# A change to a kernel

A Trainium2 kernel in raw Bass. Each change is traced through the code before it is run; then its result is given, and at the end why.

## The inputs

From the reference program:

~~~python
kernel_name = 'mk_seq_preln_d1_jaxref_r4_5f5f25'
~~~

The reference program's inputs, by name, type and shape:

~~~text
L0_attn_x: float32 [4, 512, 512]
L0_attn_W_in: float32 [2048, 512]
L0_attn_conv_w: float32 [1024, 1, 4]
L0_attn_conv_b: float32 [1024]
L0_attn_W_out: float32 [512, 1024]
L0_attn_W_mlp1: float32 [2048, 512]
L0_attn_W_mlp2: float32 [512, 2048]
L0_ffn_gate_w: float32 [16, 512]
L0_ffn_gate_b: float32 [16]
L0_ffn_w1: float32 [16, 352, 512]
L0_ffn_b1: float32 [16, 352]
L0_ffn_w2: float32 [16, 512, 352]
L0_ffn_b2: float32 [16, 512]
L0_ffn_w3: float32 [16, 352, 512]
L0_ffn_b3: float32 [16, 352]
L0_ffn_ws1: float32 [704, 512]
L0_ffn_bs1: float32 [704]
L0_ffn_ws2: float32 [512, 704]
L0_ffn_bs2: float32 [512]
L0_ffn_ws3: float32 [704, 512]
L0_ffn_bs3: float32 [704]
~~~

## The kernel

This version passes the check below. Parts that the changes do not touch are left out, as marked.

~~~python
from contextlib import ExitStack
import concourse.bass as bass
from concourse import mybir
F32 = mybir.dt.float32
F16 = mybir.dt.float16
I32 = mybir.dt.int32
U32 = mybir.dt.uint32
ALU = mybir.AluOpType
ACT = mybir.ActivationFunctionType
AX = mybir.AxisListType
P = 128
D = 512
KD = D // P
T = 2048
NB = 4
TB = T // NB
NT = TB // P
TAPS = 4
E = 16
TOP = 6
HE = 352
SHARED = 2
NTS = 3
SLOT = NTS * P
MAX_SLOTS = -(-T // SLOT)
N_SLOTS = (TOP * T + E * (SLOT - 1)) // SLOT
PER = 3
SHARED_UNITS = (3, 3)
WS = 64.0
# ... lines 30 to 32 left out
MIX, MLP, SHARED = range(3)
UP = 2 * KD * P
COLS = {MIX: UP + D, MLP: UP + 2 * D, SHARED: UP + D}
WCOLS = 4 * COLS[MLP]
# ... lines 37 to 42 stand in the diff
EARLY_ADDS = 2
TAIL_ADDS = 7
def plan():
    per = {(MIX, 0): 4, (MIX, 1): 4, (MLP, 0): 4, (MLP, 1): 4, (SHARED, 0): SHARED_UNITS[0],
           (SHARED, 1): SHARED_UNITS[1]}
    units = [(ph, g, b, c, c == n - 1) for (ph, g), n in per.items() for b in range(NB) for c in range(n)]
    at = {u[:4]: n for n, u in enumerate(units)}
    ahead = at[SHARED, 1, 0, 0]
    before, after = ({n: [] for n in range(ahead + 2)} for _ in range(2))
# ... lines 52 to 66 left out
    for b in range(NB):
        last = at[MIX, 1, b, 3]
        after[last + 2].append(("squares", 1, b))
        after[last + 2].append(("scale", 1, b))
        before[last + 5].append(("T", 1, b, 0))
        before[last + 6].append(("T", 1, b, 1))
        after[at[MLP, 0, b, 1]].append(("X", b))
        last = at[MLP, 1, b, 3]
        before[last + 2].insert(0, ("final", b))
# ... lines 76 to 82 stand in the diff
    for j, u in enumerate((51, 54, 57)):
        after[u].append(("split", 16 + j))
    first = 16 + SHARED_UNITS[0]
    for n, u in enumerate((ahead - 4, ahead - 3, ahead - 2, ahead - 1)):
        after[u].append(("split", first + n))
    def down(n):
        return [("D", n), ("evac", n)] if units[n][4] else [("D", n)]
    steps = [("stats", 0), ("center", 0), ("squares", 0, 0), ("scale", 0, 0), ("split", 0)]
# ... lines 91 to 100 left out
    places = [i for i, step in enumerate(tail) if step == "adds"]
    first, total = EARLY_ADDS * PER * (N_SLOTS - 1 - EARLY_FROM), TOP * T // P
    for n, i in reversed(list(enumerate(places))):
        tail[i:i + 1] = [("C", m) for m in range(first + TAIL_ADDS * n, min(first + TAIL_ADDS * (n + 1), total))]
    assert first + TAIL_ADDS * len(places) >= total
    return units, ahead, steps, tail
def layer(nc, x, w_mix, w_mlp, w_shared, w_moe, conv, gate_w, gate_b, out_bias, out):
# ... lines 108 to 113 stand in the diff
    tail_items = [s for s in tail if s[0] in ("U", "RU")]
    item_of.update({s: N_ITEMS + SLOT_ITEMS * N_LOOP + n for n, s in enumerate(tail_items)})
    N_SPLITS = 16 + SHARED_UNITS[0]
    R_UNITS = PER * N_SLOTS
# ... lines 118 to 125 left out
    N_MIX, N_MLP = (sum(unit[0] == kind for unit in units) for kind in (MIX, MLP))
# ... lines 127 to 130 left out
    R0 = N_AHEAD - N_MLP
    f_rows = nc.dram_tensor("f_rows", [T, D], F32, kind="Internal").ap()
    y_rows = nc.dram_tensor("y_rows", [N_SLOTS * SLOT, D], F32, kind="Internal").ap()
    token_at = nc.dram_tensor("token_at", [E * T, 1], I32, kind="Internal").ap()
    slot_dram = nc.dram_tensor("slot_dram", [P, 2], I32, kind="Internal").ap()
    with ExitStack() as ctx:
        def sb(name, shape, dt=F32):
            return ctx.enter_context(nc.sbuf_tensor(name, shape, dt))
        def sem(name):
            return ctx.enter_context(nc.semaphore(name))
        weights = sb("weights", [P, 2, 2, WCOLS], F16)
        xt = sb("xt", [P, NB, 2, KD, TB], F16)
        acc = sb("acc", [P, NB, NT, D])
        staged = sb("staged", [P, 2, COLS[MLP]])
        hidden = sb("hidden", [P, HSLOTS, 2, 2, TB], F16)
        rows = sb("rows", [P, 2, NT, D])
# ... lines 147 to 149 left out
        sil = sb("sil", [P, 2, TB])
        h32 = sb("h32", [P, TB])
        xpad = sb("xpad", [P, 2, TAPS - 1 + TB + 1])
        ident = sb("ident", [P, P])
# ... lines 154 to 158 left out
        gate16 = sb("gate16", [P, 2, KD, E], F16)
        gbias = sb("gbias", [P, E])
        score = sb("score", [P, NT, E])
        prob = sb("prob", [P, NT, E])
        biased = sb("biased", [P, NT, E + 2])
# ... lines 164 to 170 stand in the diff
        mask = sb("mask", [P, NT, E])
        mask16 = sb("mask16", [P, NT, E], F16)
        prior16 = sb("prior16", [P, NT + 1, E], F16)
# ... lines 174 to 183 left out
        shift = sb("shift", [P, E])
# ... lines 185 to 194 left out
        slot_row = sb("slot_row", [1, 2 * P], I32)
        tokens = sb("tokens", [P, E * T // P + MAX_SLOTS * NTS - T // P], I32)
        tokens_now = sb("tokens_now", [P, 2, NTS], I32)
        ring = ctx.enter_context(nc.psum_tensor("ring", [P, 4, TB], F32))
        downs = ctx.enter_context(nc.psum_tensor("downs", [P, NT, D], F32))
        w_loaded = [sem(f"w_loaded{i}") for i in range(2)]
# ... lines 201 to 203 left out
        const_loaded = sem("const_loaded")
        stored = sem("stored")
        table_set = sem("table_set")
        slot_stored = sem("slot_stored")
        slot_loaded = sem("slot_loaded")
        tokens_loaded = sem("tokens_loaded")
        out_stored = sem("out_stored")
        ident_ready = sem("ident_ready")
# ... lines 212 to 228 left out
        freed = sem("freed")
# ... lines 230 to 237 left out
        cw_ready = sem("cw_ready")
# ... lines 239 to 243 left out
        acc_added = sem("acc_added")
        dve_step = sem("dve_step")
        def got(n):
# ... lines 247 to 253 stand in the diff
            if w < 16:
                ph = (MIX, MLP)[w // 8]
                return w // 4 % 2, w % 4, COLS[ph]
            if w < N_SPLITS:
                return 0, w - 16, COLS[SHARED]
# ... lines 259 to 286 left out
        def _(sp):
            def load_x(b):
                sp.dma_start(xin, x[b * TB:(b + 1) * TB, :].rearrange("(t p) d -> p t d", p=P)).then_inc(x_loaded, 16)
            def load_w(w, source):
                if w >= 2:
                    sp.wait_ge(w_ready, w - 1)
# ... lines 293 to 299 stand in the diff
                sp.wait_ge(final_ready, b + 1)
                sp.dma_start(f_rows[b * TB:(b + 1) * TB, :].rearrange("(t p) d -> p t d", p=P), nat
                             ).then_inc(stored, 16)
            for w in range(N_SPLITS):
                load_w(w, w_mix[w] if w < 8 else w_mlp[w - 8] if w < 16 else w_shared[w - 16])
                if w in x_after:
                    n = x_after[w]
                    if n <= NB:
                        sp.wait_ge(x_used, n)
                    else:
                        sp.wait_ge(x_added, n - NB)
# ... lines 311 to 313 left out
            sp.wait_ge(slots_ready, 1)
            sp.dma_start(slot_dram, slot_i[:]).then_inc(slot_stored, 16)
            sp.wait_ge(slot_stored, 16)
            sp.dma_start(slot_row[:], slot_dram.rearrange("(a s) q -> a (s q)", a=1)).then_inc(slot_loaded, 16)
            sp.wait_ge(slot_loaded, 16)
            def load_slot(s, par):
                unit = sp.value_load(slot_row[0:1, bass.ds(s * 2 + 1, 1)], min_val=0, max_val=PER * (E - 1))
# ... lines 321 to 330 stand in the diff
                sp.dma_start(dst, yout[:]).then_inc(stored, 16)
            late = 2
            for i in range(late):
                load_slot(i, i % 2)
            with sp.Fori(0, N_SLOTS - 1 - late, 2) as j:
                for i in range(2):
# ... lines 337 to 347 stand in the diff
                    sp.wait_ge(got_used, (TOP - 1) * NB * NT + b * NT + t + 1)
                    r = b * TB + t * P
                    sp.dma_start(out[r:r + P, :], acc[:, b, t, :]).then_inc(out_stored, 16)
            sp.wait_ge(out_stored, 16 * NB * NT)
        @block.gpsimd
        def _(pool):
            pool.memset(ident[:], 0.0).then_inc(pool_step, 1)
            pool.wait_ge(pool_step, 1)
            pool.affine_select(out=ident[:], in_=ident[:], compare_op=ALU.not_equal, fill=1.0, base=0,
                               pattern=[[-1, P]], channel_multiplier=1).then_inc(ident_ready, 1)
# ... lines 358 to 361 left out
            pool.iota(token_no[:], pattern=[[P, NB * NT]], base=0, channel_multiplier=1).then_inc(pool_step, 1)
            pool.iota(first_place[:], pattern=[[T, E]], base=0, channel_multiplier=0,
                      allow_small_or_imprecise_dtypes=True).then_inc(pool_step, 1)
            pool.iota(expert_no[:], pattern=[[1, E]], base=0, channel_multiplier=0,
                      allow_small_or_imprecise_dtypes=True).then_inc(pool_step, 1)
            pool.iota(slot_no[:], pattern=[[0, 1]], base=0, channel_multiplier=1,
# ... lines 368 to 374 stand in the diff
                for t in range(NT):
                    for k in range(TOP):
                        pool.indirect_dma_start(
# ... lines 378 to 388 stand in the diff
                pool.sem_inc(gathering, 1)
                for t in range(NTS):
                    pool.indirect_dma_start(
                        rows[:, par, t, :], None, f_rows,
                        bass.IndirectOffsetOnAxis(ap=tokens_now[:, par, t:t + 1].bitcast(U32), axis=0)
                        ).then_inc(rows_loaded[par], 16)
            def rows_free(j, par):
                pool.wait_ge(filled, j * (2 * SLOT_ITEMS) + (2 * (N_ITEMS + SLOT_ITEMS * (par - 1) + 2) + 2))
            pool.wait_ge(freed, t_item(2, NB - 1, 1) + 1)
            gather(0, 0)
            gather(1, 1)
            late = 3
# ... lines 401 to 407 left out
            for n in range(NB * NT * TOP):
# ... lines 409 to 412 left out
                if n % (NB * NT) == 0:
                    pool.wait_ge(stored, 16 * (NB + FIRST_SLOTS[k]))
# ... lines 415 to 421 left out
        def _(pe):
            def up(slot, buf, base, rows_t, n_tok=TB):
                for m in range(2):
# ... lines 425 to 432 stand in the diff
                    if first and read is not None:
                        pe.wait_ge(acc_added, read[t])
                    for c in range(chunks):
                        w0 = base + UP + c * D
                        for n, (ph, pw) in enumerate(PASSES):
                            mm = pe.matmul(downs[:, t, :], hidden[:, hslot, ph, c, t * P:(t + 1) * P],
# ... lines 439 to 445 stand in the diff
                    pe.wait_ge(freed, item - 1)
                return item % 2
            def transpose_rows(slot, source, h, n_tiles=NT):
                for k in range(2):
                    for t in range(n_tiles):
                        d0 = (2 * h + k) * P
                        tr = pe.transpose(ring[:, 2 * slot + k, t * P:(t + 1) * P], source[:, t, d0:d0 + P], ident[:])
                    tr.then_inc(filled, 1)
            def up_unit(step):
# ... lines 455 to 457 left out
                if g == 0 and c == 0:
                    pe.wait_ge(freed, t_item(ph, b, 1) + 1)
                if b == 0:
# ... lines 461 to 464 left out
                    else:
                        pe.wait_ge(w_ready, N_SPLITS + R_UNITS + c + 1)
# ... lines 467 to 469 left out
            def down_unit(u):
                ph, g, b, c, last = units[u]
                if ph == MLP:
                    pe.wait_ge(freed, item_of[("U", u)] + 1)
# ... lines 474 to 476 left out
                if biased:
                    pe.wait_ge(freed, item_of[("P", b)] + 1)
                down(seq(u) % HSLOTS, 1 + (ph == MLP), *unit_weights(u), c == 0, last,
                     sums_read(run_of[u]) if run_of[u] else None, bias_of=b if biased else None)
            def transpose_slot(t, l, h):
                item = t * (2 * SLOT_ITEMS) + (N_ITEMS + SLOT_ITEMS * l + h)
                pe.wait_ge(freed, item - 1)
                par = (l + 1) % 2
                pe.wait_ge(rows_loaded[par], t * (16 * NTS) + 16 * NTS * ((l + 1) // 2 + 1))
                transpose_rows((N_ITEMS + SLOT_ITEMS * l + h) % 2, rows[:, par], h, NTS)
            def up_slot(t, item, n):
                pe.wait_ge(freed, t * (2 * SLOT_ITEMS) + (item - 1))
                pe.wait_ge(w_ready, t * (2 * PER) + (N_SPLITS + n + 1))
                buf = (n // PER + 1) % 2
                up(item % 2, buf, n % PER * COLS[SHARED],
                   lambda px, k: weights[:, buf, px, XG + k * SLOT:XG + (k + 1) * SLOT], SLOT)
            def down_slot(t, n):
                pe.wait_ge(h_ready, t * (2 * PER) + (R0 + n + 1))
# ... lines 495 to 497 left out
            def walk(order):
                for step in order:
                    kind = step[0]
                    if kind == "T":
                        _, n, b, h = step
                        s = slot_for(item_of[step])
                        if n < 2:
                            pe.wait_ge(nat_ready, NB * n + b + 1)
# ... lines 506 to 512 left out
                    elif kind == "G":
                        b = step[1]
                        s = slot_for(item_of[step])
                        pe.wait_ge(freed, t_item(2, b, 1) + 1)
                        pe.wait_ge(gate_ready, 1)
                        for t in range(NT):
                            for k in range(KD):
                                for n, (px, pw) in enumerate(PASSES):
                                    mm = pe.matmul(ring[:, 2 * s + t // 2, t % 2 * E:(t % 2 + 1) * E],
                                                   xt[:, b, px, k, t * P:(t + 1) * P], gate16[:, pw, k, :],
                                                   start=(k == 0 and n == 0), stop=(k == KD - 1 and n == 2))
                            if t % 2:
                                mm.then_inc(filled, 1)
                    elif kind == "P":
# ... lines 527 to 530 left out
                        pe.matmul(ring[:, 2 * s, 0:NT * E], ones16[:],
                                  prior16[:, 0:NT, :].rearrange("p t e -> p (t e)"),
                                  start=False, stop=True)
                        pe.matmul(ring[:, 2 * s, NT * E:(NT + 1) * E], ones16[:], prior16[:, NT, :],
# ... lines 535 to 541 stand in the diff
                        pe.wait_ge(rows_loaded[0], 16 * NTS)
                        transpose_rows(s, rows[:, 0], step[2], NTS)
                    elif kind == "RU":
                        if step[1] == 0:
                            pe.wait_ge(freed, item_of[("RT", 0, 1)] + 1)
# ... lines 547 to 550 left out
            pe.wait_ge(ident_ready, 1)
# ... lines 552 to 566 left out
        def _(act):
# ... lines 568 to 575 left out
            def centered(src, dst):
# ... lines 577 to 579 left out
                for t in range(NT):
                    ins = act.activation(dst[:, t, :], src[:, t, :], ACT.Identity, scale=small[:, 2, t:t + 1],
                                         bias=small[:, 3, t:t + 1])
# ... lines 583 to 589 left out
            def gated_unit(fill, slot, silu_slot, bias, read, hslot, done, n_tok=TB):
                act.wait_ge(filled, fill)
                act.activation(sil[:, silu_slot, 0:n_tok], ring[:, 2 * slot, 0:n_tok], ACT.Silu, scale=1 / WS,
                               bias=bias).then_inc(silu_ready, 1)
                act.wait_ge(freed, read)
                act.wait_ge(tile_done, done)
                act.activation(hidden[:, hslot, 0, 0, 0:n_tok], tmp[:, silu_slot, 0:n_tok], ACT.Copy,
                               scale=1 / WS).then_inc(h_high, 1)
# ... lines 598 to 618 left out
            def walk(order):
                nonlocal exps
                for step in order:
# ... lines 622 to 642 left out
                    elif kind == "U":
                        u = step[1]
                        ph, g, b, c, _ = units[u]
                        item = item_of[step]
                        s = item % 2
                        if ph == MIX:
# ... lines 649 to 657 left out
                            act.wait_ge(filled, 2 * item + 2)
# ... lines 659 to 662 left out
                            act.wait_ge(freed, item + 1)
# ... lines 664 to 666 left out
                        elif ph == MLP:
                            act.wait_ge(filled, 2 * item + 2)
# ... lines 669 to 676 left out
                    elif kind == "G":
                        exps += 1
                        act.wait_ge(exp_in, exps)
                        act.activation(prob[:], score[:], ACT.Exp).then_inc(exp_done, 1)
# ... lines 681 to 687 left out
                    elif kind == "Revac":
                        copy_slot(N_LOOP // 2, 0)
            def transposed_first(item, h):
                act.wait_ge(filled, 2 * item + 2)
# ... lines 692 to 701 stand in the diff
                    transposed_slot(t, l, 0)
                    transposed_slot(t, l, 1)
                    split_slot(t, n + 6)
# ... lines 705 to 712 left out
        def _(dve):
            steps_done = 0
            roots = 0
            def link(ins):
                nonlocal steps_done
                steps_done += 1
                ins.then_inc(dve_step, 1)
                dve.wait_ge(dve_step, steps_done)
# ... lines 721 to 724 left out
            def split_low(stage, buf, base, cols, high, bias):
                dve.wait_ge(w_high, high)
# ... lines 727 to 729 left out
                dve.scalar_tensor_tensor(out=weights[:, buf, 1, base:base + cols], in0=staged[:, stage, 0:cols],
                                         scalar=WS, in1=weights[:, buf, 0, base:base + cols], op0=ALU.mult,
                                         op1=ALU.subtract).then_inc(w_ready, 1)
            def statistics(src):
                for t in range(NT):
                    ins = dve.bn_stats(stats[:, t, :], src[:, t, :])
                link(ins)
                for t in range(NT):
                    ins = dve.bn_aggr(mv[:, t, :], stats[:, t, :])
                link(ins)
                dve.tensor_scalar(small[:, 0, :], mv[:, :, 1], EPS, None, ALU.add).then_inc(sqrt_in, 1)
            def center():
                root()
                link(dve.reciprocal(small[:, 2, :], small[:, 1, :]))
                dve.scalar_tensor_tensor(out=small[:, 3, :], in0=mv[:, :, 0], scalar=-1.0, in1=small[:, 2, :],
                                         op0=ALU.mult, op1=ALU.mult).then_inc(center_ready, 1)
            def squares(n, b):
                if n or b:
                    before = (n, b - 1) if b else (n - 1, NB - 1)
                    dve.wait_ge(filled, 2 * t_item(*before, 1) + 2)
                for t in range(NT):
                    ins = dve.tensor_tensor_reduce(nat[:, t, :], acc[:, b, t, :], acc[:, b, t, :], 1.0, 0.0, ALU.mult,
                                                   ALU.add, small[:, 0, t:t + 1])
                ins.then_inc(sqrt_in, 1)
            def scale_rows(src):
# ... lines 755 to 757 left out
                for t in range(NT):
                    ins = dve.tensor_scalar(nat[:, t, :], src[:, t, :], small[:, 5, t:t + 1], float(D) ** 0.5,
                                            ALU.mult, ALU.mult)
                ins.then_inc(nat_ready, 1)
            def mixer_unit(u, item):
                cc = 4 * units[u][1] + units[u][3]
                dve.wait_ge(xp_ready, u + 1)
                for tap in range(TAPS - 1):
                    ins = dve.scalar_tensor_tensor(out=tmp[:, u % 2, :], in0=xpad[:, u % 2, tap:tap + TB],
# ... lines 767 to 770 left out
                ins.then_inc(conv_ready, 1)
                dve.wait_ge(conv_silu, u + 1)
                dve.tensor_tensor(h32[:], tmp[:, u % 2, :], sil[:, u % 2, :], ALU.mult).then_inc(freed, 1)
                dve.wait_ge(h_high, u + 1)
                dve.tensor_tensor(hidden[:, u % HSLOTS, 1, 0, :], h32[:], hidden[:, u % HSLOTS, 0, 0, :],
                                  ALU.subtract).then_inc(h_ready, 1)
            def gated_unit(fill, slot, silu_at, silu_slot, bias, hslot, high, n_tok=TB):
# ... lines 778 to 784 stand in the diff
                                         op1=ALU.subtract).then_inc(h_ready, 1)
            def gate(b, item):
                s = item % 2
                dve.wait_ge(filled, 2 * item + 2)
                dve.tensor_scalar(score[:].rearrange("p (a t) e -> p a (t e)", a=2),
                                  ring[:, 2 * s:2 * s + 2, 0:2 * E], 1 / WS, None, ALU.mult).then_inc(freed, 1)
                dve.wait_ge(freed, item + 1)
                link(dve.tensor_reduce(small[:, 0, :], score[:], AX.X, ALU.max))
                dve.tensor_tensor(score[:], score[:], small[:, 0, :].unsqueeze(2).to_broadcast([P, NT, E]),
                                  ALU.subtract).then_inc(exp_in, 1)
# ... lines 795 to 801 left out
                for t in range(NT):
                    ins = dve.max(best[:, t, :], biased[:, t, :])
                link(ins)
                link(dve.memset(best[:, :, TOP:8], FLOOR))
                for t in range(NT):
# ... lines 807 to 813 stand in the diff
                dve.tensor_copy(mask16[:], mask[:])
                for t in range(NT):
                    ins = dve.tensor_tensor(prior16[:, t + 1, :], prior16[:, t, :], mask[:, t, :], ALU.add)
                    if t + 1 < NT:
                        link(ins)
                ins.then_inc(mask_ready, 1)
            def running_sum(src, bufs):
                step = 1
                for n in range(4):
                    dst = bufs[n % 2]
                    dve.tensor_copy(dst[..., 0:step], src[..., 0:step])
                    link(dve.tensor_tensor(dst[..., step:E], src[..., step:E], src[..., 0:E - step], ALU.add))
                    src, step = dst, 2 * step
# ... lines 827 to 837 stand in the diff
            def places(b):
                upto_here = running_sum(mask[:], (rank[:, 0], rank[:, 1]))
                dve.wait_ge(cw_ready, b + 1)
                link(dve.tensor_tensor(rank[:, 0], upto_here, mask[:], ALU.mult))
                def picked(src, dst):
                    for k in range(TOP):
                        link(dve.scalar_tensor_tensor(out=pick[:, k % 2], in0=rank[:, 0], scalar=float(k + 1),
                                                      in1=src[:], op0=ALU.is_equal, op1=ALU.mult))
                        ins = dve.tensor_reduce(dst[:, b, :, k], pick[:, k % 2], AX.X, ALU.add)
                    link(ins)
                picked(place, place_k)
                link(dve.tensor_copy(place_i[:], place_k[:, b]))
                dve.tensor_scalar(low_i[:], place_i[:], P - 1, None, ALU.bitwise_and)
                link(dve.tensor_scalar(high_i[:], place_i[:], 7, None, ALU.logical_shift_right))
# ... lines 852 to 859 stand in the diff
                    link(dve.scalar_tensor_tensor(out=slots_of[:], in0=count[:], scalar=float(SLOT * j),
                                                  in1=slots_of[:], op0=ALU.is_gt, op1=ALU.add))
                total = running_sum(slots_of[:], (upto[:, 0], upto[:, 1]))
                link(dve.tensor_scalar(pick[:, 0, 0, :], total, slot_no[:, 0:1], None, ALU.is_le))
                link(dve.tensor_reduce(slot_f[:, 0:1], pick[:, 0, 0, :], AX.X, ALU.add))
                link(dve.tensor_scalar(slot_f[:, 0:1], slot_f[:, 0:1], float(E - 1), None, ALU.min))
                link(dve.tensor_tensor(pick[:, 0, 1, :], total, slots_of[:], ALU.subtract))
                dve.scalar_tensor_tensor(out=shift[:], in0=pick[:, 0, 1, :], scalar=float(SLOT), in1=first_place[:],
                                         op0=ALU.mult, op1=ALU.subtract)
                link(dve.scalar_tensor_tensor(out=pick[:, 0, 2, :], in0=expert_no[:], scalar=slot_f[:, 0:1],
                                              in1=pick[:, 0, 1, :], op0=ALU.is_equal, op1=ALU.mult))
                link(dve.tensor_reduce(slot_f[:, 1:2], pick[:, 0, 2, :], AX.X, ALU.add))
                link(dve.tensor_tensor(slot_f[:, 2:3], slot_no[:], slot_f[:, 1:2], ALU.subtract))
                link(dve.tensor_scalar(slot_f[:, 2:3], slot_f[:, 2:3], float(MAX_SLOTS - 1), float(NTS), ALU.min,
                                       ALU.mult))
                link(dve.scalar_tensor_tensor(out=slot_f[:, 3:4], in0=slot_f[:, 0:1], scalar=float(T // P),
                                              in1=slot_f[:, 2:3], op0=ALU.mult, op1=ALU.add))
                dve.tensor_copy(slot_i[:, 0:1], slot_f[:, 3:4])
                dve.tensor_scalar(slot_i[:, 1:2], slot_f[:, 0:1], float(PER), None, ALU.mult).then_inc(slots_ready, 1)
            def out_rows(b):
                eq = h32[:, 0:NT * TOP * E].rearrange("p (n e) -> p n e", e=E)
                link(dve.tensor_copy(place_i[:], place_k[:, b]))
                link(dve.tensor_scalar(low_i[:], place_i[:], T.bit_length() - 1, None, ALU.logical_shift_right))
                link(dve.tensor_copy(expert_f[:], low_i[:].rearrange("p t k -> p (t k)")))
                link(dve.tensor_tensor(eq, expert_f[:].unsqueeze(2).to_broadcast([P, NT * TOP, E]),
                                       expert_no[:].unsqueeze(1).to_broadcast([P, NT * TOP, E]), ALU.is_equal))
                link(dve.tensor_tensor(eq, eq, shift[:].unsqueeze(1).to_broadcast([P, NT * TOP, E]), ALU.mult))
# ... lines 887 to 899 stand in the diff
                w = N_SPLITS + n
                buf = (n // PER + 1) % 2
                split_low(w % 2, buf, n % PER * COLS[SHARED], COLS[SHARED], t * (2 * PER) + (w + 1),
                          ebias[:, buf, n % PER])
            adds = 0
            def add_output(n):
# ... lines 906 to 908 left out
                if k:
                    dve.wait_ge(got_used, n - NB * NT + 1)
                dve.scalar_tensor_tensor(out=acc[:, b, t, :], in0=got(n), scalar=weight_k[:, b, t, k:k + 1],
                                         in1=acc[:, b, t, :], op0=ALU.mult, op1=ALU.add).then_inc(got_used, 1)
                adds = n + 1
            def walk(order):
                for step in order:
                    kind = step[0]
                    if kind == "split":
                        w = step[1]
                        buf, j, cols = split_place(w)
# ... lines 920 to 932 left out
                    elif kind == "X":
                        b = step[1]
                        dve.wait_ge(x_loaded, 16 * (NB + b + 1))
                        dve.tensor_tensor(acc[:, b], acc[:, b], xin, ALU.add).then_inc(x_added, 1)
                        dve.wait_ge(x_added, b + 1)
                    elif kind == "T":
                        _, n, b, h = step
                        s = item_of[step] % 2
                        dve.wait_ge(t_high, 2 * (NB * n + b) + h + 1)
                        dve.tensor_tensor(xt[:, b, 1, 2 * h:2 * h + 2, :], ring[:, 2 * s:2 * s + 2, :],
                                          xt[:, b, 0, 2 * h:2 * h + 2, :], ALU.subtract).then_inc(freed, 1)
                    elif kind == "U":
                        u = step[1]
                        ph, g, b, c, _ = units[u]
                        item = item_of[step]
# ... lines 948 to 950 left out
                        elif ph == MLP:
                            dve.wait_ge(h_high, u + 1)
                            dve.scalar_tensor_tensor(out=hidden[:, u % HSLOTS, 1, :, :],
                                                     in0=ring[:, 2 * s:2 * s + 2, :], scalar=0.0,
                                                     in1=hidden[:, u % HSLOTS, 0, :, :], op0=ALU.max,
                                                     op1=ALU.subtract).then_inc(freed, 1)
# ... lines 957 to 959 left out
                    elif kind == "evac":
# ... lines 961 to 971 left out
                        if (ph, g) == (MLP, 1):
                            statistics(acc[:, b])
                    elif kind == "G":
                        gate(step[1], item_of[step])
                    elif kind == "P":
# ... lines 977 to 987 stand in the diff
                        else:
                            unit_slot(N_LOOP // 2, N_ITEMS, step[1] % (2 * PER))
                    elif kind == "C":
# ... lines 991 to 1010 stand in the diff
                    for _ in range(early):
                        add_output(adds)
            with dve.Fori(0, EARLY_FROM // 2) as t:
                for l in range(2):
                    slot(t, l, 0)
# ... lines 1016 to 1018 left out
def layouts(a):
    import numpy as np
    def up(w, c0):
        rows = w[c0:c0 + P]
        return np.transpose(rows.reshape(P, KD, P), (2, 1, 0)).reshape(P, KD * P)
    w_in, w_out = a["L0_attn_W_in"], a["L0_attn_W_out"]
    w_mix = np.stack([np.concatenate([up(w_in, c * P), up(w_in, 1024 + c * P), w_out[:, c * P:(c + 1) * P].T], 1)
                      for c in range(8)])
    w1, w2 = a["L0_attn_W_mlp1"], a["L0_attn_W_mlp2"]
    w_mlp = np.stack([np.concatenate([up(w1, 2 * c * P), up(w1, (2 * c + 1) * P)]
# ... lines 1029 to 1036 left out
    w_shared = expert_units(a["L0_ffn_ws1"], a["L0_ffn_ws3"], a["L0_ffn_ws2"].T, a["L0_ffn_bs1"], a["L0_ffn_bs3"])
    w_moe = np.concatenate([expert_units(a["L0_ffn_w1"][e], a["L0_ffn_w3"][e], a["L0_ffn_w2"][e].T, a["L0_ffn_b1"][e],
                                         a["L0_ffn_b3"][e]) for e in range(E)], 0)
    conv = np.concatenate([a["L0_attn_conv_w"][:, 0, :], a["L0_attn_conv_b"][:, None]], 1)
# ... lines 1041 to 1048 stand in the diff
    from concourse.bass_utils import run_bass_kernel_spmd
    arrays = {n: np.ascontiguousarray(v) for n, v in layouts({n: np.asarray(v) for n, v in inputs.items()}).items()}
    nc = bacc.Bacc("TRN2", target_bir_lowering=False, num_devices=1)
    args = [nc.dram_tensor(n, v.shape, F32, kind="ExternalInput").ap() for n, v in arrays.items()]
    args.append(nc.dram_tensor("out", (T, D), F32, kind="ExternalOutput").ap())
    layer(nc, *args)
    got = run_bass_kernel_spmd(nc, [arrays], core_ids=[0])
    return got.results[0]["out"].reshape(NB, TB, D)
~~~

## The check

Each version is built for the chip and then run in the instruction-level simulator with its race detector on. The run must end, and the outputs must be finite and agree with the reference within bounds. A version can fail by a data race, a semaphore race, a deadlock, NaN or inf, wrong values, a read of memory that it has not written, or a refusal by the build. The simulator fills memory that was never written with NaN and refuses most reads of bytes that still belong to an earlier tile.

## Change 1, to the kernel above

~~~diff
--- before.py
+++ after.py
@@ -37,6 +37,8 @@
 XG = WCOLS - KD * SLOT
 PASSES = ((0, 0), (0, 1), (1, 0))
 HSLOTS = 3
+BIAS_AT = (0, 32, 64)
+BIAS_ROWS = 96
 ROWBUFS = 8
 FIRST_SLOTS = [min(N_SLOTS, (TOP * T + (E - TOP + k + 1) * (SLOT - 1)) // SLOT) for k in range(TOP)]
 EARLY_FROM = FIRST_SLOTS[0] + 1
@@ -76,7 +78,8 @@
         for n, step in enumerate((("T", 2, b, 0), ("T", 2, b, 1), ("G", b), ("P", b))):
             before[last + 3 + n].append(step)
         after[last + 6].append(("places", b))
-        after[at[MLP, 1, NB - 1, 3] + 7 + b].append(("rows", b))
+        after[at[MLP, 1, NB - 1, 3] + 8 + b].append(("rows", b))
+    after[at[MLP, 1, NB - 1, 3] + 7].append(("slots",))
     for group in range(3):
         for j in range(4):
             after[16 * group + 3 * j + 3].append(("split", 4 * (group + 1) + j))
@@ -108,6 +111,7 @@
     units, N_AHEAD, steps, tail = plan()
     items = [s for s in steps if s[0] in ("T", "U", "G", "P", "RT", "RU")]
     item_of = {s: n for n, s in enumerate(items)}
+    LEAD = 2
     N_ITEMS = len(items)
     SLOT_ITEMS = 2 + PER
     N_LOOP = N_SLOTS - 1
@@ -164,7 +168,10 @@
         marked = sb("marked", [P, NT, E + 2])
         best = sb("best", [P, NT, 8])
         cw = sb("cw", [P, NT, E])
-        ob = sb("ob", [E + 1, D])
+        cw16 = sb("cw16", [P, NT, BIAS_ROWS], F16)
+        ob = sb("ob", [BIAS_ROWS, D])
+        ob16 = sb("ob16", [BIAS_ROWS, D], F16)
+        ident16 = sb("ident16", [P, P], F16)
         ebias = sb("ebias", [P, 2, 4, 2])
         ones16 = sb("ones16", [P, P], F16)
         before16 = sb("before16", [P, P], F16)
@@ -247,7 +254,8 @@
             c0 = PER * COLS[SHARED] + n % 2 * 2 * D
             return weights[:, n % ROWBUFS // 4, n // 2 % 2, c0:c0 + 2 * D].bitcast(F32)
         def cwt(b):
-            return got(b)[0:E + 1, :]
+            c0 = PER * COLS[SHARED] + b % 2 * TB
+            return weights[0:BIAS_ROWS, 0, b // 2, c0:c0 + TB]
         def got_tile(n):
             return n // (NB * NT), n // NT % NB, n % NT
         def split_place(w):
@@ -293,7 +301,7 @@
                 sp.dma_start(staged[:, w % 2, 0:source.shape[-1]], source).then_inc(w_loaded[w % 2], 16)
             load_x(0)
             for dst, src in ((convp[:], conv), (gate32[:], gate_w), (gbias[:], gate_b.partition_broadcast(P)),
-                             (ob[:], out_bias)):
+                             *((ob[r:r + E + 1, :], out_bias) for r in BIAS_AT)):
                 sp.dma_start(dst, src).then_inc(const_loaded, 16)
             x_after = {1: 1, 4: 2, 6: 3, 8: 4, 14: 5, 15: 6, 16: 7}
             def store_f(b):
@@ -321,10 +329,10 @@
                 for c in range(PER):
                     n = par * PER + c
                     sp.wait_ge(w_ready, s * PER + (N_SPLITS + c - 1))
-                    place_now = (N_SPLITS + n) % 2
-                    sp.dma_start(staged[:, place_now, 0:COLS[SHARED] + 2],
+                    stage = (N_SPLITS + n) % 2
+                    sp.dma_start(staged[:, stage, 0:COLS[SHARED] + 2],
                                  w_moe[bass.ds(unit + c, 1), :, :].rearrange("a p n -> (a p) n")
-                                 ).then_inc(w_loaded[place_now], 16)
+                                 ).then_inc(w_loaded[stage], 16)
             def store_slot(s):
                 sp.wait_ge(acc_added, s * NTS + (NT * N_RUNS + NTS))
                 dst = y_rows.rearrange("(q p) d -> p q d", p=P)[:, bass.ds(s * NTS, NTS), :]
@@ -337,11 +345,11 @@
                     load_slot(j + (late + i), i)
                     store_slot(j + i)
             load_slot(N_SLOTS - 1, 0)
-            for i in range(max(SHARED_UNITS[1], late + 1)):
-                if i < SHARED_UNITS[1]:
-                    load_w(N_SPLITS + R_UNITS + i, w_shared[SHARED_UNITS[0] + i])
-                if i < late + 1:
-                    store_slot(N_SLOTS - 1 - late + i)
+            store_slot(N_SLOTS - 1 - late)
+            for i in range(SHARED_UNITS[1]):
+                load_w(N_SPLITS + R_UNITS + i, w_shared[SHARED_UNITS[0] + i])
+            for i in range(late):
+                store_slot(N_SLOTS - late + i)
             for b in range(NB):
                 for t in range(NT):
                     sp.wait_ge(acc_added, sums(N_RUNS + N_SLOTS + b) + t + 1)
@@ -368,7 +376,8 @@
                       allow_small_or_imprecise_dtypes=True).then_inc(pool_step, 1)
             pool.memset(tokens[:], 0).then_inc(pool_step, 1)
             pool.wait_ge(pool_step, 8)
-            pool.dma_start(token_at.rearrange("(p q) a -> p (q a)", p=P), tokens[:, 0:E * T // P]).then_inc(table_set, 16)
+            pool.dma_start(token_at.rearrange("(p q) a -> p (q a)", p=P), tokens[:, 0:E * T // P]
+                           ).then_inc(table_set, 16)
             pool.wait_ge(table_set, 16)
             for b in range(NB):
                 pool.wait_ge(places_ready, b + 1)
@@ -378,11 +387,13 @@
                             token_at, bass.IndirectOffsetOnAxis(ap=table_i[:, b, t, k:k + 1].bitcast(U32), axis=0),
                             token_no[:, b * NT + t:b * NT + t + 1], None).then_inc(table_set, 16)
             pool.wait_ge(table_set, 16 * (1 + NB * NT * TOP))
-            pool.dma_start(tokens[:, 0:E * T // P], token_at.rearrange("(p q) a -> p (q a)", p=P)).then_inc(tokens_loaded, 16)
+            pool.dma_start(tokens[:, 0:E * T // P], token_at.rearrange("(p q) a -> p (q a)", p=P)
+                           ).then_inc(tokens_loaded, 16)
             pool.wait_ge(tokens_loaded, 16)
             pool.wait_ge(slot_loaded, 16)
             def gather(s, par):
-                column = pool.value_load(slot_row[0:1, bass.ds(s * 2, 1)], min_val=0, max_val=(E - 1) * (T // P) + (MAX_SLOTS - 1) * NTS)
+                column = pool.value_load(slot_row[0:1, bass.ds(s * 2, 1)], min_val=0,
+                                         max_val=(E - 1) * (T // P) + (MAX_SLOTS - 1) * NTS)
                 pool.tensor_copy(tokens_now[:, par, :], tokens[:, bass.ds(column, NTS)]).then_inc(now_ready, 1)
                 pool.wait_ge(stored, 16 * NB)
                 pool.wait_ge(now_ready, s + 1)
@@ -425,8 +436,8 @@
                     for k in range(KD):
                         w0 = base + (m * KD + k) * P
                         for n, (pw, px) in enumerate(PASSES):
-                            mm = pe.matmul(ring[:, 2 * slot + m, 0:n_tok], weights[:, buf, pw, w0:w0 + P], rows_t(px, k),
-                                           start=(k == 0 and n == 0), stop=(k == KD - 1 and n == 2))
+                            mm = pe.matmul(ring[:, 2 * slot + m, 0:n_tok], weights[:, buf, pw, w0:w0 + P],
+                                           rows_t(px, k), start=(k == 0 and n == 0), stop=(k == KD - 1 and n == 2))
                     mm.then_inc(filled, 1)
             def down(hslot, chunks, buf, base, first, last, read, n_tiles=NT, bias_of=None):
                 for t in range(n_tiles):
@@ -439,7 +450,8 @@
                                            weights[:, buf, pw, w0:w0 + D], start=(first and c == 0 and n == 0),
                                            stop=(last and bias_of is None and c == chunks - 1 and n == 2))
                     if bias_of is not None:
-                        mm = pe.matmul(downs[:, t, :], cwt(bias_of)[:, t * P:(t + 1) * P], ob[:], start=False, stop=True)
+                        mm = pe.matmul(downs[:, t, :], cwt(bias_of)[:, t * P:(t + 1) * P], ob16[:],
+                                       start=False, stop=True)
                     mm.then_inc(tile_done, 1)
             def slot_for(item):
                 if item >= 2:
@@ -535,7 +547,8 @@
                                   start=True, stop=True).then_inc(filled, 1)
                         pe.wait_ge(cw_ready, step[1] + 1)
                         for t in range(NT):
-                            tr = pe.transpose(ring[0:E, 2 * s + 1, t * P:(t + 1) * P], cw[:, t, :], ident[:])
+                            tr = pe.transpose(ring[0:BIAS_ROWS, 2 * s + 1, :].bitcast(F16)[:, t * P:(t + 1) * P],
+                                              cw16[:, t, :], ident16[:])
                         tr.then_inc(filled, 1)
                     elif kind == "RT":
                         s = slot_for(item_of[step])
@@ -692,10 +705,11 @@
                 x0 = XG + 2 * h * SLOT
                 act.activation(weights[:, 1, 0, x0:x0 + 2 * SLOT].rearrange("p (k t) -> p k t", k=2),
                                ring[:, 2 * (item % 2):2 * (item % 2) + 2, 0:SLOT], ACT.Copy).then_inc(t_high, 1)
-            act.wait_ge(const_loaded, 64)
+            walk(steps[:LEAD])
+            act.wait_ge(const_loaded, 16 * 6)
             act.activation(gate16[:, 0], gate32[:], ACT.Copy, scale=WS).then_inc(gate_high, 1)
             act.wait_ge(const_scaled, 1)
-            walk(steps)
+            walk(steps[LEAD:])
             with act.Fori(0, N_LOOP // 2) as t:
                 for l in range(2):
                     i, n = N_ITEMS + SLOT_ITEMS * l, PER * l
@@ -778,7 +792,8 @@
                 dve.wait_ge(filled, fill)
                 dve.wait_ge(silu_ready, silu_at)
                 dve.scalar_tensor_tensor(out=tmp[:, silu_slot, 0:n_tok], in0=ring[:, 2 * slot + 1, 0:n_tok],
-                                         scalar=bias, in1=sil[:, silu_slot, 0:n_tok], op0=ALU.add, op1=ALU.mult).then_inc(freed, 1)
+                                         scalar=bias, in1=sil[:, silu_slot, 0:n_tok], op0=ALU.add, op1=ALU.mult
+                                         ).then_inc(freed, 1)
                 dve.wait_ge(h_high, high)
                 dve.scalar_tensor_tensor(out=hidden[:, hslot, 1, 0, 0:n_tok], in0=tmp[:, silu_slot, 0:n_tok],
                                          scalar=1 / WS, in1=hidden[:, hslot, 0, 0, 0:n_tok], op0=ALU.mult,
@@ -807,7 +822,12 @@
                     ins = dve.match_replace(marked[:, t, :], best[:, t, :], biased[:, t, :], TAKEN)
                 link(ins)
                 link(dve.tensor_tensor(mask[:], marked[:, :, 0:E], biased[:, :, 0:E], ALU.not_equal))
-                dve.tensor_tensor(cw[:], mask[:], prob[:], ALU.mult).then_inc(cw_ready, 1)
+                link(dve.tensor_tensor(cw[:], mask[:], prob[:], ALU.mult))
+                high, high_too, low = (cw16[:, :, r:r + E] for r in BIAS_AT)
+                dve.tensor_scalar(high_too, cw[:], WS, None, ALU.mult)
+                link(dve.tensor_scalar(high, cw[:], WS, None, ALU.mult))
+                dve.scalar_tensor_tensor(out=low, in0=cw[:], scalar=WS, in1=high, op0=ALU.mult, op1=ALU.subtract
+                                         ).then_inc(cw_ready, 1)
                 if b:
                     dve.wait_ge(filled, 2 * item_of[("P", b - 1)] + 2)
                     link(dve.tensor_copy(prior16[:, 0, :], prior16[:, NT, :]))
@@ -827,11 +847,10 @@
                 return src
             def ranks(b, item):
                 s = item % 2
-                link(dve.memset(cwt(b), 1.0))
                 dve.wait_ge(filled, 2 * item + 2)
                 if b == NB - 1:
                     dve.tensor_copy(count[:], ring[:, 2 * s, NT * E:(NT + 1) * E])
-                dve.tensor_copy(cwt(b)[0:E, :], ring[0:E, 2 * s + 1, :])
+                dve.tensor_copy(cwt(b), ring[0:BIAS_ROWS, 2 * s + 1, :].bitcast(F16)[:, 0:TB])
                 dve.tensor_tensor(place[:], ring[:, 2 * s, 0:NT * E].rearrange("p (t e) -> p t e", t=NT),
                                   first_place[:].unsqueeze(1).to_broadcast([P, NT, E]), ALU.add).then_inc(freed, 1)
                 dve.wait_ge(freed, item + 1)
@@ -852,8 +871,6 @@
                 dve.scalar_tensor_tensor(out=table_i[:, b], in0=low_i[:], scalar=float(E * T // P), in1=high_i[:],
                                          op0=ALU.mult, op1=ALU.add).then_inc(places_ready, 1)
                 picked(cw, weight_k)
-                if b == NB - 1:
-                    slot_table()
             def slot_table():
                 link(dve.tensor_scalar(slots_of[:], count[:], 0.0, None, ALU.is_gt))
                 for j in range(1, MAX_SLOTS):
@@ -887,13 +904,14 @@
                 link(dve.tensor_reduce(expert_f[:], eq, AX.X, ALU.add))
                 link(dve.tensor_tensor(out_i[:, b].rearrange("p t k -> p (t k)"), expert_f[:],
                                        place_k[:, b].rearrange("p t k -> p (t k)"), ALU.add))
-            def transposed_low(item, s, high, buf, h):
+            def transposed_low(s, high, buf, h):
                 dve.wait_ge(t_high, high)
                 x0 = XG + 2 * h * SLOT
                 parts = [weights[:, buf, p, x0:x0 + 2 * SLOT].rearrange("p (k t) -> p k t", k=2) for p in range(2)]
                 dve.tensor_tensor(parts[1], ring[:, 2 * s:2 * s + 2, 0:SLOT], parts[0], ALU.subtract).then_inc(freed, 1)
             def unit_slot(t, item, n):
-                gated_unit(t * (4 * SLOT_ITEMS) + (2 * item + 2), item % 2, t * (2 * PER) + (R0 - N_MIX + n + 1), (R0 + n) % 2,
+                gated_unit(t * (4 * SLOT_ITEMS) + (2 * item + 2), item % 2,
+                           t * (2 * PER) + (R0 - N_MIX + n + 1), (R0 + n) % 2,
                            ebias[:, (n // PER + 1) % 2, n % PER, 1:2], (N_AHEAD + n) % HSLOTS,
                            t * (2 * PER) + (N_AHEAD + n + 1), SLOT)
             def split_slot(t, n):
@@ -977,11 +995,13 @@
                         ranks(step[1], item_of[step])
                     elif kind == "places":
                         places(step[1])
+                    elif kind == "slots":
+                        slot_table()
                     elif kind == "rows":
                         out_rows(step[1])
                     elif kind == "RT":
                         item = item_of[step]
-                        transposed_low(item, item % 2, 24 + step[2] + 1, 1, step[2])
+                        transposed_low(item % 2, 24 + step[2] + 1, 1, step[2])
                     elif kind == "RU":
                         if step[1] < 2:
                             unit_slot(0, item_of[step], step[1])
@@ -991,20 +1011,31 @@
                         add_output(step[1])
             dve.memset(xpad[:], 0.0)
             dve.memset(biased[:], FLOOR)
+            link(dve.memset(cw16[:], 0.0))
+            for r in BIAS_AT[0:2]:
+                dve.memset(cw16[:, :, r + E:r + E + 1], WS)
+            link(dve.memset(ob16[:], 0.0))
+            dve.wait_ge(ident_ready, 1)
+            dve.tensor_copy(ident16[:], ident[:])
             dve.memset(prior16[:], 0.0)
-            dve.wait_ge(const_loaded, 64)
+            walk(steps[:LEAD])
+            dve.wait_ge(const_loaded, 16 * 6)
             dve.tensor_scalar(convp[:, :, TAPS - 1:TAPS], convp[:, :, TAPS - 1:TAPS], 1 / WS, None, ALU.mult
                               ).then_inc(const_scaled, 1)
-            link(dve.tensor_scalar(ob[:], ob[:], WS, None, ALU.mult))
+            high, low, high_too = (slice(r, r + E + 1) for r in BIAS_AT)
+            for part in (high, low, high_too):
+                ins = dve.tensor_copy(ob16[part, :], ob[part, :])
+            link(ins)
+            dve.tensor_tensor(ob16[low, :], ob[low, :], ob16[low, :], ALU.subtract)
             dve.wait_ge(pool_step, 8)
             dve.wait_ge(gate_high, 1)
             dve.scalar_tensor_tensor(out=gate16[:, 1], in0=gate32[:], scalar=WS, in1=gate16[:, 0], op0=ALU.mult,
                                      op1=ALU.subtract).then_inc(gate_ready, 1)
-            walk(steps)
+            walk(steps[LEAD:])
             def slot(t, l, early):
                 i, n = N_ITEMS + SLOT_ITEMS * l, PER * l
                 for h in range(2):
-                    transposed_low(None, (i + h) % 2, t * 4 + (24 + 2 * (l + 1) + h + 1), l % 2, h)
+                    transposed_low((i + h) % 2, t * 4 + (24 + 2 * (l + 1) + h + 1), l % 2, h)
                 for c in range(2, 2 + PER):
                     split_slot(t, n + c + 4)
                     unit_slot(t, i + c, n + c)
@@ -1041,8 +1072,8 @@
     conv = np.transpose(conv.reshape(8, P, TAPS + 1), (1, 0, 2))
     gate_w = np.transpose(a["L0_ffn_gate_w"].reshape(E, KD, P), (2, 1, 0))
     out_bias = np.concatenate([a["L0_ffn_b2"], a["L0_ffn_bs2"][None]], 0)
-    return {"x": a["L0_attn_x"].reshape(T, D), "w_mix": w_mix, "w_mlp": w_mlp, "w_shared": w_shared, "w_moe": w_moe, "conv": conv,
-            "gate_w": gate_w, "gate_b": a["L0_ffn_gate_b"], "out_bias": out_bias}
+    return {"x": a["L0_attn_x"].reshape(T, D), "w_mix": w_mix, "w_mlp": w_mlp, "w_shared": w_shared, "w_moe": w_moe,
+            "conv": conv, "gate_w": gate_w, "gate_b": a["L0_ffn_gate_b"], "out_bias": out_bias}
 def kernel(**inputs):
     import numpy as np
     import concourse.bacc as bacc
~~~

### Trace

1. Hunks in order.
- Constants `BIAS_AT = (0, 32, 64)`, `BIAS_ROWS = 96`.
- `plan()`: "rows" moves from +7+b to +8+b, and a "slots" step enters at +7.
- `LEAD = 2`.
- Tiles `cw16`, `ob16` and `ident16` are new; `ob` grows to 96 partitions.
- `cwt(b)` becomes an F16 [96, 512] view inside `weights`.
- `out_bias` is loaded three times, so `const_loaded` reaches 96.
- SP: `place_now` is renamed, and the tail loads and stores are reordered.
- Pool and `up`: line wraps only.
- PE: the bias matmul reads `ob16`; P transposes `cw16` into ring viewed as F16.
- ACT and DVE walk `steps[:LEAD]` before the constants.
- `gate` builds `cw16`; `ranks` drops the memset and copies 96 rows.
- `slot_table` leaves `places`; `transposed_low` loses `item`.
- DVE set-up gains memsets, the ident copy and the ob split.

2. Plan indices. Units: MIX 0-31, MLP 32-63, SHARED group 0 64-75, so `ahead` = 76 and the dicts run 0..77. `at[MLP,1,3,3]` = 63. places(3) sits at 69, "slots" at 70, "rows" at 71..74. All keys exist. `count` is written in ranks(3), before 69. `shift` is written at 70 and first read by `out_rows` at 71. Splits of the routed weights begin at `ahead - 4` = 72, and their loads need `slots_ready`, which is raised at 70, so there is no cycle. The flattening code is left out, as are the end of the PE kind chain and parts of the ACT one; "places" and "rows" are already handled only by DVE in the printed parts.

3. Does `slot_table` find its scratch intact? It uses `pick`, `slots_of`, `upto` and `slot_f`. The last `pick` use in places is `picked(cw, weight_k)`, which ends in `link(ins)`. That closes it.

4. Where does the new `cwt` live? COLS[SHARED] = 1024 + 512 = 1536, so c0 = 4608 + (b%2)*512, ending at 5632 at most. WCOLS = 8192 and XG = 8192 - 1536 = 6656. The buffer is 0, pass plane b//2. Splits of 3-unit groups write 0..4608, the gathered rows start at 6656, so both miss it. MLP group 0 (w 8..11, buffer 0, 2048 columns each) does cover it, and its last reader is unit 47. The first write is ranks(0), around unit 57, after `dve.wait_ge(filled, 2 * item + 2)`, which PE raises in program order after unit 47.

5. The old cwt(1) lay in got(1); the new one lies in got(0)'s 4608..5632. Can a gather into got(0) overwrite it early? The visible gate is `pool.wait_ge(stored, 16 * (NB + FIRST_SLOTS[k]))`. Those stores follow `store_slot`, whose `acc_added` threshold is `s * NTS + (NT * N_RUNS + NTS)`, past all N_RUNS of earlier runs. The exact `biased` condition is left out; the old layout also shared got(0..3), so bias reads must precede slot stores. No overwrite follows.

6. P transposes. Input cw16[:, t, :] is [128, 96] F16, the identity is F16, the output [96, 128] F16. Dtypes match, as the Trainium skill asks of a transpose writing its input dtype to PSUM. Columns t*128, 128 elements: pairs start on 4-byte boundaries and have even length, so each element lands at its own address per the PSUM page. Four tiles fill 1024 of 2048 bytes in bank 2s+1. DVE reads the F16 of [0:TB], exactly those bytes, and PSUM reads of any dtype are allowed.

7. Are all 96 columns of `cw16` written? `link(dve.memset(cw16[:], 0.0))` covers all, then columns 16 and 48 get WS; `gate` rewrites 0:16, 32:48 and 64:80 only, so the constant columns survive. With transposition every `cwt` row is written, which replaces the removed memset to 1.0.

8. Is `cw16` overwritten while PE reads it? gate(1) comes at unit 60, after ranks(0) at 57, which waited for the second `filled` of P(0), raised on the last transpose. For gate(3) at 68, P(2) was at 65. Ordered.

9. `cw` order: `link` on cw, then high_too, then linked high, then low carrying `cw_ready`. Low reads a completed high; high_too precedes high on the FIFO and the link. PE waits `cw_ready` before transposing.

10. Arithmetic. Rows 0..16: f16(64·cw) against high ob; rows 32..48: the same against the ob remainder; rows 64..80: low cw against high ob, with row 80 of cw zero. The sum is 64·(cw·ob) to about 2^-22. The shared-bias row gets 64·(high + low). Formerly ob carried WS; now cw does, so downs keeps its scale. No F16 overflow: weights of order one times 64.

11. ob set-up. Three DMAs fill partitions 0-16, 32-48 and 64-80. DMAs: conv, gate_w, gate_b plus three = six, 96 in all, and both waits read `16 * 6`, the full count. Copies start at quadrant boundaries with 17 partitions. The copies are linked; the subtraction then reads ob16[low] complete, both inputs starting at 32. Gap rows are zero in ob16. PE reads ob16 after `freed` of P, a later DVE increment. `ident16` follows `dve.wait_ge(ident_ready, 1)`, and its PE read follows `cw_ready`.

12. LEAD. steps[0:2] are stats 0 and center 0. DVE sends `sqrt_in`, ACT answers, DVE sends `center_ready`; neither engine waits for constants inside the printed part of these. Afterwards ACT raises `gate_high`, then waits `const_scaled`; DVE raises `const_scaled` before waiting `gate_high`. No cycle. The xpad memset still precedes `const_scaled`, before ACT writes xpad in a U step.

13. SP tail. N_SLOTS = 18416 // 384 = 47. The Fori runs j = 0..42, loading 2..45 and storing 0..43. Then load 46, store 44, three shared loads, store 45, store 46. Those shared loads wait w_ready N_SPLITS + 141 + i - 1, exactly what a slot 47 would wait. The loop's `split_slot(t, n + 6)` at n = 135 is 141, so those splits fall in slot 45's iteration. Does copying slot 45 need a store stuck behind them? It needs store 44, now issued before them. Slot 46's copy needs store 45, whose preceding loads need only split 141 at most. No deadlock.

14. Space. Growth is 768 + 1024 + 256 = 2048 bytes per partition; `ob` keeps its 2048. The total cannot be formed since many tiles are left out.

15. Weighing. No fault closed as certain or likely. The riskiest access is the 96-row `cwt` copy into `weights` at 4608..5632, closed by `dve.wait_ge(filled, 2 * item + 2)` before it and the `stored` wait before got is refilled. Residual doubt is the unseen space and step flattening. The forecast is a pass.

Verdict before the run: it passes the check (chance of passing: 86 in 100).

### Result

The version passed the check.

## Why change 1 passed

A near version read memory that it had not written, or went out of bounds:

~~~text
RuntimeError: Attempt to read data for sbuf tensor shift (id: 51) accessed memory that's uninitialized
~~~

From that version to this one (the hunks that bear on the fault; 8 others are left out):

~~~diff
--- before.py
+++ after.py
@@ -77,7 +77,8 @@
         before[last + 2].insert(0, ("final", b))
         for n, step in enumerate((("T", 2, b, 0), ("T", 2, b, 1), ("G", b), ("P", b))):
-            before[last + 3 + n + (n == 3 and b == NB - 1)].append(step)
-        after[last + 6 + (b == NB - 1)].append(("places", b))
-        after[at[MLP, 1, NB - 1, 3] + 7 + b].append(("rows", b))
+            before[last + 3 + n].append(step)
+        after[last + 6].append(("places", b))
+        after[at[MLP, 1, NB - 1, 3] + 8 + b].append(("rows", b))
+    after[at[MLP, 1, NB - 1, 3] + 7].append(("slots",))
     for group in range(3):
         for j in range(4):
@@ -867,6 +872,4 @@
                                          op0=ALU.mult, op1=ALU.add).then_inc(places_ready, 1)
                 picked(cw, weight_k)
-                if b == NB - 1:
-                    slot_table()
             def slot_table():
                 link(dve.tensor_scalar(slots_of[:], count[:], 0.0, None, ALU.is_gt))
@@ -992,4 +996,6 @@
                     elif kind == "places":
                         places(step[1])
+                    elif kind == "slots":
+                        slot_table()
                     elif kind == "rows":
                         out_rows(step[1])
~~~

The easiest break is `shift`: `out_rows` multiplies by it, and only `slot_table` writes it. Both run on DVE, so the order in which `plan()` lists the steps decides. The rule comes from the code and the message.

Here `at[MLP, 1, NB - 1, 3]` is 63. "places" for block 3 lands in `after[69]`, `("slots",)` in `after[70]`, and "rows" for blocks 0 to 3 in `after[71]` to `after[74]`. The line `after[at[MLP, 1, NB - 1, 3] + 8 + b].append(("rows", b))` keeps the first read behind the write.

The near version delayed block 3's "places" by `(b == NB - 1)` to `after[70]`, with `slot_table()` still called inside it. Its "rows" for block 0 was also put in `after[70]`, during the pass b = 0 of the plan loop, before b = 3 appended "places". DVE therefore ran `out_rows(0)` first, and the message names `shift` as uninitialized. In the kernel before the change, "places" at 69 stood ahead of "rows" at 70, which protected the same read.

The bias path also holds in the simulator: six constant loads are awaited as `16 * 6`, and all 96 columns of `cw16` are zeroed before use. A chip run of this version is not run.

The trace in hindsight. The forecast was right. Step 2 decided it: "`shift` is written at 70 and first read by `out_rows` at 71", which is the order the near version broke. Recounted against the code: units 63 and 76, 47 slots, 141 routed units, the shared-load waits of 159 to 161, `cwt` at 4608 to 5632, and 2048 bytes of growth; all agree. Step 5 rested partly on the left-out condition for `biased`, step 12 on unseen ACT lines, and step 14 on unseen tiles. The pass settles the space doubt for the build, and the step-flattening doubt for this run in the simulator.

To carry over. When a plan keyed by unit number is shifted, list the steps landing on each key in append order, and check that a step producing a table (here `slot_table` writing `shift`) precedes every step that reads it.
